# A change to a kernel

A Trainium2 kernel in raw Bass. Each change is traced through the code before it is run; then its result is given, and at the end why.

## The inputs

From the reference program:

~~~python
kernel_name = 'mk_seq_postln_d1_jaxref_r8_549e9b'
_drawn_inputs = setup_inputs
def setup_inputs(seed: int=0):
    np.random.seed(seed)
    _w = jnp.asarray
    def _L0_attn_setup():
        import jax, jax.numpy as jnp
        import numpy as np
        HEAD_NUM = 16
        NEG_BIG = 1000000.0
        key = jax.random.key(seed)
        ks = jax.random.split(key, 5)
        E = 128
        B, S = (1, 512)
        x = jax.random.normal(ks[0], (B, S, E), dtype=jnp.float32)
        W1 = jax.random.normal(ks[1], (E, 3 * E), dtype=jnp.float32) * (1.0 / np.sqrt(E))
        b1 = jax.random.normal(ks[2], (3 * E,), dtype=jnp.float32) * 0.02
        Wp = jax.random.normal(ks[3], (E, E), dtype=jnp.float32) * (1.0 / np.sqrt(E))
        bp = jax.random.normal(ks[4], (E,), dtype=jnp.float32) * 0.02
        return {'x': x, 'W1': W1, 'b1': b1, 'Wp': Wp, 'bp': bp}
    _L0_attn_in = _L0_attn_setup()
    def _L0_ffn_setup():
        import jax, jax.numpy as jnp
        import numpy as np
        DIM = 128
        def _reference_tuple_inner(x, W_r, W_k, W_v, mu_r, mu_k):
            B, T, C = x.shape
            x_prev = jnp.concatenate([jnp.zeros((B, 1, C), x.dtype), x[:, :-1, :]], axis=1)
            xr = mu_r * x + (1.0 - mu_r) * x_prev
            xk = mu_k * x + (1.0 - mu_k) * x_prev
            r = jax.nn.sigmoid(jnp.einsum('btc,dc->btd', xr, W_r))
            k = jnp.einsum('btc,dc->btd', xk, W_k)
            k_act = jnp.square(jax.nn.relu(k))
            out = r * jnp.einsum('btc,dc->btd', k_act, W_v)
            new_state = x[:, -1, :]
            return (out, new_state)
        key = jax.random.key(seed)
        ks = jax.random.split(key, 6)
        B, T, C = (8, 256, DIM)
        x = jax.random.normal(ks[0], (B, T, C), dtype=jnp.float32)
        s = 1.0 / np.sqrt(C)
        W_r = jax.random.uniform(ks[1], (C, C), jnp.float32, -s, s)
        W_k = jax.random.uniform(ks[2], (C, C), jnp.float32, -s, s)
        W_v = jax.random.uniform(ks[3], (C, C), jnp.float32, -s, s)
        mu_r = jax.random.uniform(ks[4], (C,), jnp.float32)
        mu_k = jax.random.uniform(ks[5], (C,), jnp.float32)
        return {'x': x, 'W_r': W_r, 'W_k': W_k, 'W_v': W_v, 'mu_r': mu_r, 'mu_k': mu_k}
    _L0_ffn_in = _L0_ffn_setup()
    _d = {'L0_attn_x': _L0_attn_in['x'], 'L0_attn_W1': _L0_attn_in['W1'], 'L0_attn_b1': _L0_attn_in['b1'], 'L0_attn_Wp': _L0_attn_in['Wp'], 'L0_attn_bp': _L0_attn_in['bp'], 'L0_ffn_W_r': _L0_ffn_in['W_r'], 'L0_ffn_W_k': _L0_ffn_in['W_k'], 'L0_ffn_W_v': _L0_ffn_in['W_v'], 'L0_ffn_mu_r': _L0_ffn_in['mu_r'], 'L0_ffn_mu_k': _L0_ffn_in['mu_k']}
    _x0 = _d['L0_attn_x']
    _d['L0_attn_x'] = jax.random.normal(jax.random.fold_in(jax.random.key(seed), 1), (16, 512, 128), dtype=_x0.dtype)
    del _x0
    return _d
def setup_inputs(seed=0):
    import zlib
    import numpy as np
    out = dict(_drawn_inputs(seed))
    spreads = {}
    factors = {'L0_attn_b1': 3.065, 'L0_attn_bp': 2.784, 'L0_ffn_W_r': 3.182, 'L0_ffn_mu_r': 6.298}
    for name, (base, spread) in spreads.items():
        noise = np.random.default_rng([zlib.crc32(name.encode()), seed]).standard_normal(out[name].shape)
        drawn = base * np.exp(spread * noise) if base else spread * noise
        out[name] = jnp.asarray(drawn.astype(out[name].dtype))
    for name, factor in factors.items():
        out[name] = (out[name] * factor).astype(out[name].dtype)
    return out
~~~

## The kernel

This version passes the check below. Parts that the changes do not touch are left out, as marked.

~~~python
from contextlib import ExitStack
import concourse.bass as bass
from concourse import mybir
F32 = mybir.dt.float32
BF16 = mybir.dt.bfloat16
ACT = mybir.ActivationFunctionType
ALU = mybir.AluOpType
AX_X = mybir.AxisListType.X
P = 128
BATCH, SEQ, E = 16, 512, 128
HEADS, DH = 16, 8
PAIRS = HEADS // 2
BLK = 64
NBLK = SEQ // BLK
TT = SEQ // P
CHUNKS = NBLK // 2 + 1
GROUPS = 2 * CHUNKS
QUARTET = 4
TERMS = 6 * DH
MROWS = 2
LEADING = 3 * DH
PARTS = 3
# ... lines 23 to 40 stand in the diff
def active(stage, b):
    return not is_static(b) or 0 <= b + OFFSET[stage] < BATCH
def before(stage, b):
    n = b + OFFSET[stage]
    return min(max(n, 0), BATCH) if is_static(b) else n
def spare_before(b, name=None):
    n = 0
    for stage in ("A", "S", "T", "D", "E"):
        uses = sum(s == stage for s, _ in SPARE_USES.values())
        n = n + uses * before(stage, b)
    for _, (stage, use) in sorted(SPARE_USES.items()):
        if use == name:
            break
# ... lines 54 to 59 stand in the diff
    return [(NBLK - 1 - c, 0, BLK * (NBLK - c)), (c - 1, BLK * (NBLK - c), BLK * c)]
def exp_chunk(c):
# ... lines 62 to 64 left out
def block_program(nc, x, W1, b1, Wp, bp, Wr, Wk, Wv, mu_r, mu_k, consts, out):
    with ExitStack() as ctx:
        def sb(name, shape, dt=F32):
            return ctx.enter_context(nc.sbuf_tensor(name, shape, dt))
        def ps(name, shape):
            return ctx.enter_context(nc.psum_tensor(name, shape, F32))
        def sem(name):
# ... lines 72 to 97 stand in the diff
        rowmax = sb("rowmax", [P, 2, PAIRS, NBLK])
        negmax = sb("negmax", [QUARTET * NBLK, P])
# ... lines 100 to 107 stand in the diff
        stats = sb("stats", [P, 2, TT, 6])
# ... lines 109 to 114 stand in the diff
        scaled = sb("scaled", [P, 2, SEQ])
# ... lines 116 to 123 stand in the diff
        result = sb("result", [P, TT, E])
        tps = ps("tps", [P, 2, SEQ])
        sps = ps("sps", [P, 2, 2, SEQ])
        ops = ps("ops", [P, SEQ])
        spare = ps("spare", [P, SEQ])
# ... lines 129 to 135 stand in the diff
        setup_act = sem("setup_act")
        setup_dve = sem("setup_dve")
        armed = sem("armed")
        xa_in = sem("xa_in")
        xres_in = sem("xres_in")
# ... lines 141 to 151 stand in the diff
        max_high = sem("max_high")
        max_split = sem("max_split")
# ... lines 154 to 157 left out
        masked_first = sem("masked_first")
        masked = sem("masked")
# ... lines 160 to 171 stand in the diff
        scaled_done = sem("scaled_done")
# ... lines 173 to 186 stand in the diff
            if is_static(value):
                if value > 0:
                    eng.wait_ge(semaphore, value)
            else:
                value = eng.to_reg(value)
# ... lines 192 to 197 stand in the diff
            with eng.Fori(LOOP_FROM, LOOP_TO, 2) as b:
                step(b, LOOP_FROM % 2)
# ... lines 200 to 203 left out
        @block.sync
        def _(sp):
# ... lines 206 to 211 stand in the diff
                (mus[:, 0:1], mu_r.rearrange("(n o) -> n o", o=1)),
# ... lines 213 to 224 stand in the diff
                    for qk_i, operand, order in ((0, qop, (0, 0, 1)), (1, kop, (2, 1, 2))):
                        src = d_parts[par, qk_i, hh, prs]
                        for i, part in enumerate(order):
                            sp.dma_start(operand[r + DH * i:r + DH * i + DH, par, prs, :],
# ... lines 229 to 235 stand in the diff
                wait(sp, max_out, 16 * (count + 1))
                for hh in range(2):
                    r = BLK * hh + TERMS
                    sp.dma_start(qop[r:r + MROWS, par, QUARTET * half:QUARTET * half + QUARTET, :],
                                 d_max[half, :, hh].rearrange("i r q -> i (r q)")).then_inc(max_in[half], 16)
            def step(b, par):
                other = 1 - par
                if active("S", b):
# ... lines 244 to 262 stand in the diff
                    sp.dma_start(xa[:, other], x[b + OFFSET["X"]].rearrange("(t p) e -> p t e", p=P)).then_inc(xa_in, 16)
                if active("D", b):
# ... lines 265 to 304 stand in the diff
                return nc.tensor.transpose(spare[0:QUARTET * NBLK, 0:P], src, ident)
            def tokens_by_weights(tokensT, weights):
                for t in range(TT):
                    last = nc.tensor.matmul(spare[:, P * t:P * t + P], tokensT[:, P * t:P * t + P], weights,
                                            start=True, stop=True)
                return last
            def spare_use(b, par, g, place):
# ... lines 312 to 314 left out
                wait(pe, spare_read, spare_before(b, use))
                if use == "xT":
                    wait(pe, xa_in, 16 * (before("A", b) + 1))
# ... lines 318 to 326 stand in the diff
                elif use == "max1":
                    wait(pe, s_reduced, 2 * GROUPS * (before("T", b) + 1))
                    last = rowmax_transpose(par, 1)
# ... lines 330 to 346 stand in the diff
                elif use == "gate":
                    last = tokens_by_weights(mixed[:, 0], wffT[:, 0, :])
# ... lines 349 to 351 left out
                last.then_inc(spare_written, 1)
            def t_chunk(b, par, g, i):
                n = 4 * GROUPS * before("T", b) + 4 * g + i
                half, c = divmod(g, CHUNKS)
                if c == 0 and i == 0:
                    wait(pe, max_in[half], 32 * (before("T", b) + 1))
# ... lines 358 to 366 left out
            def s_chunk(b, par, g, i):
                n = 2 * GROUPS * before("S", b) + 2 * g + i
                half, c = divmod(g, CHUNKS)
                if c == 0 and i == 0:
                    wait(pe, ops_in[half], 256 * (before("S", b) + 1))
                wait(pe, s_reduced, n - 1)
                for k in range(2):
# ... lines 374 to 381 left out
                                             skip_group_check=True)
                    for j, (a, off, w) in enumerate(blocks):
                        last = nc.tensor.matmul(sps[:, i, k, off + w - BLK:off + w], dup[:], qmask[:],
                                                start=False, stop=j == len(blocks) - 1, skip_group_check=True)
                last.then_inc(s_done, 1)
            def pv(entries, par, g):
                half, c = divmod(g, CHUNKS)
# ... lines 389 to 395 stand in the diff
                    for t in range(QUARTET):
                        last = nc.tensor.matmul(ops[32 * t:32 * t + 32, BLK * a:SEQ],
                                                vop[:, par, a, :, :, QUARTET * half + t].rearrange("k s d -> k (s d)"),
                                                probs[:, g % 2, t, off:off + w],
                                                start=c == 0, stop=c == CHUNKS - 1, skip_group_check=True)
                last.then_inc(pv_done, 1)
            def step(b, par):
                for g in range(GROUPS):
# ... lines 404 to 410 left out
                        t_chunk(b, par, g, 2)
                        t_chunk(b, par, g, 3)
                    if active("S", b):
                        s_chunk(b, 1 - par, g, 1)
                    if g == 0 and active("D", b):
                        pv(before("D", b), 1 - par, GROUPS - 1)
                    elif g > 0 and active("T", b):
                        pv(before("T", b), par, g - 1)
                    spare_use(b, par, g, 1)
            run_steps(pe, step)
# ... lines 421 to 435 stand in the diff
                    m = 2 * n + (0 if use == "max0" else 1)
# ... lines 437 to 447 stand in the diff
                    wait(act, mixed_done, 2 * n)
                    ins = nc.scalar.copy(hT[:, 1:SEQ + 1], spare[:])
                elif use == "key":
# ... lines 451 to 458 stand in the diff
                half, c = divmod(g, CHUNKS)
                if i == 0:
                    wait(act, pv_done, GROUPS * n + g - 1)
                wait(act, t_done, 4 * GROUPS * n + 4 * g + i + 1)
# ... lines 463 to 490 stand in the diff
            dve.wait_ge(vop_cleared, 1)
            for par in range(2):
# ... lines 493 to 499 stand in the diff
                order = "c (h p d) -> c h p d" if i < 2 else "c (h d p) -> c h p d"
                nc.vector.tensor_copy(
                    w1p[:, i, :].rearrange(order, h=2, d=DH),
                    w1[:].rearrange("c (p h i d) -> c i h p d", h=2, i=3, d=DH)[:, i])
                last = nc.vector.tensor_copy(
                    rowsp[:, i, :].rearrange(order, h=2, d=DH),
                    rows[:, 0:3 * E].rearrange("c (p h i d) -> c i h p d", h=2, i=3, d=DH)[:, i])
            last.then_inc(setup_dve, 1)
            dve.wait_ge(setup_dve, 1)
            dve.wait_ge(setup_act, 2)
            nc.vector.memset(half_power[:], -0.5).then_inc(armed, 1)
            def reduce_chunk(b, par, g, i):
                n = 2 * GROUPS * before("S", b) + 2 * g + i
                half, c = divmod(g, CHUNKS)
# ... lines 514 to 517 left out
                last.then_inc(s_reduced, 1)
            def layer_norm_moments(src, i, n, ready, value, done_stats, done_moments):
                wait(dve, ready, value)
                for t in range(TT):
                    last = nc.vector.bn_stats(out=stats[:, i, t, :], in_=src[:, t, :])
                last.then_inc(done_stats, 1)
# ... lines 524 to 526 left out
                last.then_inc(done_moments, 1)
            def spare_use(b, par, g, place):
                stage, use = SPARE_USES.get((g, place), (None, None))
                if stage is None or not active(stage, b):
# ... lines 531 to 546 stand in the diff
                    wait(dve, spare_written, written)
# ... lines 548 to 582 stand in the diff
            nc.gpsimd.memset(vop[:], 0.0).then_inc(vop_cleared, 1)
            pool.wait_ge(armed, 1)
            def mask_group(b, g):
                n = before("T", b)
                wait(pool, exp_done, 4 * GROUPS * n + 4 * g + 4)
                for hh in range(2):
                    if hh == 1:
                        wait(pool, masked_first, GROUPS * n + g + 1)
                    for _, off, _ in exp_chunk(g % CHUNKS):
                        v = probs[0:BLK * (hh + 1), g % 2, :, off:off + BLK]
# ... lines 593 to 638 stand in the diff
                        .then_inc(mixed_done, 1)
            def step(b, par):
# ... lines 641 to 663 stand in the diff
                        n = before("D", b)
# ... lines 665 to 686 stand in the diff
INPUTS = ["L0_attn_x", "L0_attn_W1", "L0_attn_b1", "L0_attn_Wp", "L0_attn_bp",
# ... lines 688 to 700 left out
~~~

## The check

Each version is built for the chip and then run in the instruction-level simulator with its race detector on. The run must end, and the outputs must be finite and agree with the reference within bounds. A version can fail by a data race, a semaphore race, a deadlock, NaN or inf, wrong values, a read of memory that it has not written, or a refusal by the build. The simulator fills memory that was never written with NaN and refuses most reads of bytes that still belong to an earlier tile. The race detector takes semaphore waits and drains, with what follows from them, as order. Queue order serves between TensorE's matmuls and transposes, except in the row-tile case below; on another engine it does not order a compute instruction's write after an earlier compute instruction's read, whatever the distance. It also counts as data races, when nothing orders them, two engines on one PSUM bank and 32-partition quadrant, reads included; two matmuls from different row tiles of one tiling mode into one bank and quadrant; and two Pool instructions in which different Q7 cores both read or both write the same 16 partitions, the cores being counted from each operand's start partition. A wait on an engine's compute instruction covers its earlier compute instructions. Most reads of SBUF or PSUM bytes last written under another tensor's name are refused, padding included.

## Change 1, to the kernel above

~~~diff
--- before.py
+++ after.py
@@ -23,18 +23,18 @@
 EPS = 1e-5
 MASKED = -1e30
 SCALE = DH ** -0.5
-C_IDENT, C_SUMS, C_DUP, C_MASK, C_END = 0, 128, 256, 384, 448
+C_IDENT, C_DUP, C_MASK, C_END = 0, 128, 256, 320
 OFFSET = {"X": 3, "A": 2, "S": 1, "T": 0, "D": -1, "E": -2}
 FIRST_STEP, LOOP_FROM, LOOP_TO, LAST_STEP = -3, 2, 12, 17
 SPARE_USES = {
-    (0, 0): ("T", "max1"), (0, 1): ("A", "xT"),
-    (1, 0): ("A", "q"), (1, 1): ("A", "k"),
-    (2, 0): ("E", "key"), (2, 1): ("D", "sums0"),
-    (3, 0): ("E", "gate"), (3, 1): ("D", "sums1"),
-    (4, 0): ("E", "value"), (4, 1): ("A", "v"),
-    (5, 0): ("S", "max0"),
-    (6, 0): ("D", "project"),
-    (8, 0): ("D", "hT"),
+    (0, 0): ("A", "xT"), (0, 1): ("A", "q"),
+    (1, 0): ("T", "max1"), (1, 1): ("A", "k"),
+    (2, 0): ("E", "hT"), (2, 1): ("D", "sums0"),
+    (3, 0): ("D", "sums1"), (3, 1): ("S", "v"),
+    (4, 0): ("E", "key"), (4, 1): ("E", "gate"),
+    (5, 0): ("D", "attnT"), (5, 1): ("S", "max0"),
+    (6, 0): ("E", "value"),
+    (7, 0): ("D", "project"),
 }
 def is_static(b):
     return isinstance(b, int)
@@ -54,6 +54,9 @@
         if name is not None and active(stage, b):
             n = n + 1
     return n
+def last_use(b, name):
+    stage = next(s for s, use in SPARE_USES.values() if use == name)
+    return spare_before(b - 1, name) + (1 if active(stage, b - 1) else 0)
 def max_chunk(c):
     if c == 0 or c == CHUNKS - 1:
         return [(NBLK - 1 - c, 0, BLK * (NBLK - c))]
@@ -72,26 +75,24 @@
             return ctx.enter_context(nc.semaphore(name))
         cst = sb("cst", [P, C_END])
         ident = cst[:, C_IDENT:C_IDENT + P]
-        sums_sel = cst[:, C_SUMS:C_SUMS + P]
         dup = sb("dup", [BLK, P], BF16)
         qmask = sb("qmask", [BLK, BLK], BF16)
         w1 = sb("w1", [E, 3 * E])
         w1p = sb("w1p", [E, 3, E])
         wff = sb("wff", [E, 3, E])
         wffT = sb("wffT", [E, 3, E])
-        wpp = sb("wpp", [P, 2, E])
+        wp = sb("wp", [E, E])
         rows = sb("rows", [1, 4 * E])
         rowsp = sb("rowsp", [1, 3, E])
         ones = sb("ones", [1, P])
-        bias = sb("bias", [P, 3 * E])
+        bias = sb("bias", [P, 2 * E])
+        vcol = sb("vcol", [E, 1])
         mus = sb("mus", [P, 2])
         half_power = sb("half_power", [P, TT])
         xa = sb("xa", [P, 2, TT, E])
-        xT = sb("xT", [P, SEQ])
-        qk = sb("qk", [P, 2, SEQ])
+        xT = sb("xT", [P, 2, SEQ])
         qk_rest = sb("qk_rest", [P, 2, SEQ])
         qk_parts = sb("qk_parts", [P, 2 * PARTS, SEQ], BF16)
-        vnat = sb("vnat", [P, TT, 2, DH * PAIRS])
         qop = sb("qop", [P, 2, PAIRS, SEQ], BF16)
         kop = sb("kop", [P, 2, PAIRS, SEQ], BF16)
         vop = sb("vop", [P, 2, NBLK, 4, DH, PAIRS])
@@ -100,8 +101,9 @@
         negmax_parts = sb("negmax_parts", [QUARTET * NBLK, MROWS, P], BF16)
         probs = sb("probs", [P, 2, QUARTET, SEQ])
         osum = sb("osum", [P, 2, SEQ])
-        inv = sb("inv", [P, 2, SEQ])
-        attn = sb("attn", [P, 2, SEQ])
+        inv = sb("inv", [P, 2, TT, QUARTET, 2])
+        attn = sb("attn", [P, TT, HEADS, DH])
+        attnT = sb("attnT", [E, SEQ])
         xres = sb("xres", [P, TT, E])
         xbias = sb("xbias", [P, TT, E])
         y = sb("y", [P, TT, E])
@@ -109,6 +111,7 @@
         moments = sb("moments", [P, 2, TT, 2])
         vareps = sb("vareps", [P, 2, TT])
         rstd = sb("rstd", [P, 2, TT])
+        shift = sb("shift", [P, 2, TT])
         h = sb("h", [P, 2, TT, E])
         hT = sb("hT", [P, SEQ + 1])
         step_d = sb("step_d", [P, SEQ])
@@ -116,8 +119,6 @@
         mixed = sb("mixed", [P, 2, SEQ])
         krelu = sb("krelu", [P, SEQ])
         ksq = sb("ksq", [P, SEQ])
-        egate = sb("egate", [P, SEQ])
-        egate1 = sb("egate1", [P, SEQ])
         gate = sb("gate", [P, SEQ])
         gated = sb("gated", [P, SEQ])
         z = sb("z", [P, TT, E])
@@ -129,7 +130,6 @@
         d_parts = nc.dram_tensor("d_parts", (2, 2, 2, PAIRS, DH, PARTS, SEQ), BF16, kind="Internal").ap()
         d_max = nc.dram_tensor("d_max", (2, MROWS, 2, QUARTET * NBLK, BLK), BF16, kind="Internal").ap()
         weights_in = sem("weights_in")
-        wpp_cleared = sem("wpp_cleared")
         kop_cleared = sem("kop_cleared")
         vop_cleared = sem("vop_cleared")
         setup_pe = sem("setup_pe")
@@ -141,11 +141,11 @@
         spare_written = sem("spare_written")
         spare_read = sem("spare_read")
         qk_split = sem("qk_split")
-        split_step = sem("split_step")
-        qk_copied = sem("qk_copied")
+        qk_high = sem("qk_high")
+        qk_middle = sem("qk_middle")
         parts_out = sem("parts_out")
         ops_in = [sem("ops_in0"), sem("ops_in1")]
-        vop_in = sem("vop_in")
+        vop_copied = sem("vop_copied")
         s_done = sem("s_done")
         s_reduced = sem("s_reduced")
         max_copied = sem("max_copied")
@@ -160,12 +160,13 @@
         pv_done = sem("pv_done")
         o_copied = sem("o_copied")
         inv_done = sem("inv_done")
-        attn_done = sem("attn_done")
+        attnT_copied = sem("attnT_copied")
         xbias_done = sem("xbias_done")
         stats_done = sem("stats_done")
         moments_done = sem("moments_done")
         vareps_done = sem("vareps_done")
         rstd_done = sem("rstd_done")
+        shift_done = sem("shift_done")
         h_done = sem("h_done")
         hT_copied = sem("hT_copied")
         step_done = sem("step_done")
@@ -173,14 +174,12 @@
         mixed_done = sem("mixed_done")
         krelu_done = sem("krelu_done")
         ksq_done = sem("ksq_done")
-        egate_done = sem("egate_done")
-        egate1_done = sem("egate1_done")
-        gate_done = sem("gate_done")
         z_done = sem("z_done")
         stats2_done = sem("stats2_done")
         moments2_done = sem("moments2_done")
         vareps2_done = sem("vareps2_done")
         rstd2_done = sem("rstd2_done")
+        shift2_done = sem("shift2_done")
         result_done = sem("result_done")
         stored = sem("stored")
         def wait(eng, semaphore, value, alone=True):
@@ -192,6 +191,8 @@
                 if alone:
                     eng.wait_ge(armed, 1)
                 eng.wait_ge(semaphore, value)
+        def part(i, t):
+            return qk_parts[:, t if i == 0 else 2 * PARTS - 1 - t, :]
         def run_steps(eng, step):
             for b in range(FIRST_STEP, LOOP_FROM):
                 step(b, b % 2)
@@ -206,6 +207,7 @@
             for dst, src in (
                 (cst[:], consts),
                 (w1[:], W1),
+                (wp[:], Wp),
                 (wff[:, 0, :], Wr), (wff[:, 1, :], Wk), (wff[:, 2, :], Wv),
                 (rows[:, 0:3 * E], b1.rearrange("(o n) -> o n", o=1)),
                 (rows[:, 3 * E:], bp.rearrange("(o n) -> o n", o=1)),
@@ -213,12 +215,7 @@
                 (mus[:, 1:2], mu_k.rearrange("(n o) -> n o", o=1)),
             ):
                 sp.dma_start(dst, src).then_inc(weights_in, 16)
-            sp.wait_ge(wpp_cleared, 1)
-            for half in range(2):
-                for t in range(QUARTET):
-                    r = (half * QUARTET + t) * 2 * DH
-                    sp.dma_start(wpp[32 * t:32 * t + 2 * DH, half, :], Wp[r:r + 2 * DH, :]).then_inc(weights_in, 16)
-            def load_operands(n, batch, par, half):
+            def load_operands(par, half):
                 prs = slice(QUARTET * half, QUARTET * half + QUARTET)
                 for hh in range(2):
                     r = BLK * hh
@@ -229,7 +226,7 @@
                                          src[:, :, part, :].rearrange("p d n -> d p n")).then_inc(ops_in[half], 16)
                         sp.dma_start(operand[r + LEADING:r + TERMS, par, prs, :],
                                      src.rearrange("p d t n -> (d t) p n")).then_inc(ops_in[half], 16)
-            def load_max(b, stage, par, half, count):
+            def load_max(par, half, count):
                 wait(sp, max_split, count + 1)
                 sp.dma_start(d_max[half].rearrange("i h r q -> r i h q"),
                              negmax_parts[:].rearrange("r i (h q) -> r i h q", h=2)).then_inc(max_out, 16)
@@ -244,19 +241,9 @@
                     wait(sp, parts_out, 16 * before("A", b))
                     wait(sp, t_done, 4 * GROUPS * before("T", b))
                     wait(sp, s_done, 2 * GROUPS * before("S", b))
-                    load_operands(b, None, other, 1)
+                    load_operands(other, 1)
                 if active("T", b):
-                    load_max(b, "T", par, 1, 2 * before("T", b) + 1)
-                if active("S", b):
-                    wait(sp, pv_done, GROUPS * before("T", b) + (1 if active("T", b) else 0))
-                    wait(sp, spare_read, spare_before(b))
-                    wait(sp, vop_in, 64 * before("S", b))
-                    for half in range(2):
-                        for hh in range(2):
-                            sp.dma_start(
-                                vop[BLK * hh:BLK * hh + BLK, other, :, hh].rearrange(
-                                    "k (t two) d p -> k two t (d p)", two=2)[:, half],
-                                vnat[BLK * half:BLK * half + BLK, :, hh, :]).then_inc(vop_in, 16)
+                    load_max(par, 1, 2 * before("T", b) + 1)
                 if active("X", b):
                     wait(sp, spare_written, spare_before(b, "xT") + 1 if active("A", b) else spare_before(b))
                     wait(sp, xa_in, 16 * before("X", b))
@@ -265,40 +252,41 @@
                     wait(sp, xbias_done, before("D", b))
                     sp.dma_start(xres[:], x[b + OFFSET["D"]].rearrange("(t p) e -> p t e", p=P)).then_inc(xres_in, 16)
                 if active("A", b):
-                    wait(sp, qk_split, before("A", b) + 1)
+                    wait(sp, qk_split, 2 * (before("A", b) + 1))
                     wait(sp, ops_in[0], 256 * before("A", b))
                     wait(sp, ops_in[1], 256 * before("S", b))
                     sp.dma_start(d_parts[par].rearrange("k h p d t n -> (h p d) k t n"),
                                  qk_parts[:].rearrange("r (k t) n -> r k t n", k=2)).then_inc(parts_out, 16)
                 if active("S", b):
-                    load_max(b, "S", other, 0, 2 * before("S", b))
+                    load_max(other, 0, 2 * before("S", b))
                 if active("A", b):
                     wait(sp, parts_out, 16 * (before("A", b) + 1))
                     if active("T", b):
                         wait(sp, t_done, 4 * GROUPS * before("T", b) + 4 * CHUNKS)
                     if active("S", b):
                         wait(sp, s_done, 2 * GROUPS * before("S", b) + GROUPS)
-                    load_operands(b, None, par, 0)
+                    load_operands(par, 0)
                 if active("E", b):
                     wait(sp, result_done, before("E", b) + 1)
                     sp.dma_start(out[b + OFFSET["E"]].rearrange("(t p) e -> p t e", p=P), result[:]).then_inc(stored, 16)
             sp.wait_ge(kop_cleared, 1)
-            sp.wait_ge(vop_cleared, 2)
             run_steps(sp, step)
             sp.wait_ge(stored, 16 * BATCH)
         @block.tensor
         def _(pe):
-            pe.wait_ge(weights_in, 16 * 17)
+            pe.wait_ge(weights_in, 16 * 10)
             for i in range(3):
                 last = nc.tensor.transpose(spare[:, E * i:E * i + E], wff[:, i, :], ident)
             last.then_inc(setup_pe, 1)
             pe.wait_ge(setup_act, 1)
             pe.wait_ge(setup_dve, 1)
-            for i in range(2):
-                nc.tensor.matmul(spare[:, i:i + 1], rowsp[:, i, :], ones[:, 0:1], start=True, stop=True)
-            nc.tensor.matmul(spare[:, E:2 * E], ones[:], rowsp[:, 2, :], start=True, stop=True)
-            nc.tensor.matmul(spare[:, 2 * E:3 * E], ones[:], rows[:, 3 * E:], start=True, stop=True).then_inc(setup_pe, 1)
+            for i in range(3):
+                last = nc.tensor.matmul(spare[:, i:i + 1], rowsp[:, i, :], ones[:, 0:1], start=True, stop=True)
+            last.then_inc(setup_pe, 1)
             pe.wait_ge(setup_act, 2)
+            nc.tensor.matmul(spare[:, E:2 * E], ones[:], rows[:, 3 * E:], start=True, stop=False)
+            nc.tensor.matmul(spare[:, E:2 * E], vcol[:].to_broadcast([E, P]), wp[:], start=False, stop=True)\
+                .then_inc(setup_pe, 1)
             pe.wait_ge(armed, 1)
             def rowmax_transpose(par, half):
                 src = rowmax[:, par, QUARTET * half:QUARTET * half + QUARTET, :].rearrange("p a b -> p (a b)")
@@ -318,9 +306,14 @@
                     for t in range(TT):
                         last = nc.tensor.transpose(spare[:, P * t:P * t + P], xa[:, par, t, :], ident)
                 elif use in ("q", "k"):
-                    last = nc.tensor.matmul(spare[:], w1p[:, "qk".index(use), :], xT[:], start=True, stop=True)
+                    last = nc.tensor.matmul(spare[:], w1p[:, "qk".index(use), :], xT[:, par], start=True, stop=True)
                 elif use == "v":
-                    last = tokens_by_weights(xT, w1p[:, 2, :])
+                    for a in range(NBLK):
+                        for hh in range(2):
+                            last = nc.tensor.matmul(
+                                spare[BLK * hh:BLK * hh + BLK, BLK * a:BLK * a + BLK],
+                                xT[:, 1 - par, BLK * a:BLK * a + BLK], w1p[:, 2, BLK * hh:BLK * hh + BLK],
+                                start=True, stop=True)
                 elif use == "max0":
                     wait(pe, s_reduced, 2 * GROUPS * before("S", b) + GROUPS)
                     last = rowmax_transpose(1 - par, 0)
@@ -330,17 +323,20 @@
                 elif use in ("sums0", "sums1"):
                     half = int(use[-1])
                     wait(pe, o_copied, 2 * before("D", b) + half + 1)
-                    last = nc.tensor.matmul(spare[:], sums_sel, osum[:, half, :], start=True, stop=True)
+                    for t in range(TT):
+                        last = nc.tensor.transpose(spare[:, P * t:P * t + P], osum[:, half, P * t:P * t + P], ident)
+                elif use == "attnT":
+                    wait(pe, spare_read, spare_before(b, "sums1") + 1)
+                    for t in range(TT):
+                        last = nc.tensor.transpose(spare[:, P * t:P * t + P],
+                                                   attn[:, t].rearrange("q h d -> q (h d)"), ident)
                 elif use == "project":
-                    wait(pe, attn_done, 2 * (before("D", b) + 1))
+                    wait(pe, attnT_copied, before("D", b) + 1)
+                    last = tokens_by_weights(attnT, wp[:])
+                elif use == "hT":
+                    wait(pe, h_done, before("E", b) + 1)
                     for t in range(TT):
-                        for half in range(2):
-                            last = nc.tensor.matmul(spare[:, P * t:P * t + P], attn[:, half, P * t:P * t + P],
-                                                    wpp[:, half, :], start=half == 0, stop=half == 1)
-                elif use == "hT":
-                    wait(pe, h_done, before("D", b) + 1)
-                    for t in range(TT):
-                        last = nc.tensor.transpose(spare[:, P * t:P * t + P], h[:, 1 - par, t, :], ident)
+                        last = nc.tensor.transpose(spare[:, P * t:P * t + P], h[:, par, t, :], ident)
                 elif use == "key":
                     wait(pe, mixed_done, 2 * (before("E", b) + 1))
                     last = nc.tensor.matmul(spare[:], wffT[:, 1, :], mixed[:, 1, :], start=True, stop=True)
@@ -389,7 +385,7 @@
                 if c == 0:
                     wait(pe, o_copied, 2 * entries + half)
                     if half == 0:
-                        wait(pe, vop_in, 64 * (entries + 1))
+                        wait(pe, vop_copied, entries + 1)
                 wait(pe, masked, GROUPS * entries + g + 1)
                 blocks = exp_chunk(c)
                 for a, off, w in blocks:
@@ -421,15 +417,18 @@
         @block.scalar
         def _(act):
             act.wait_ge(setup_pe, 1)
-            nc.scalar.copy(wffT[:].rearrange("p a b -> p (a b)"), spare[:, 0:3 * E]).then_inc(setup_act, 1)
+            nc.scalar.copy(wffT[:, 0:2].rearrange("p a b -> p (a b)"), spare[:, 0:2 * E])
+            nc.scalar.activation(wffT[:, 2, :], spare[:, 2 * E:3 * E], ACT.Copy, scale=0.5).then_inc(setup_act, 1)
             act.wait_ge(setup_pe, 2)
             nc.scalar.copy(bias[:, 0:2], spare[:, 0:2])
-            nc.scalar.copy(bias[:, E:3 * E], spare[:, E:3 * E]).then_inc(setup_act, 1)
-            act.wait_ge(setup_act, 2)
+            nc.scalar.copy(vcol[:], spare[:, 2:3]).then_inc(setup_act, 1)
+            act.wait_ge(setup_pe, 3)
+            nc.scalar.copy(bias[:, E:2 * E], spare[:, E:2 * E]).then_inc(setup_act, 1)
+            act.wait_ge(setup_act, 3)
             act.wait_ge(armed, 1)
             def spare_use(b, par, g, place):
                 stage, use = SPARE_USES.get((g, place), (None, None))
-                if stage is None or not active(stage, b) or use in ("v", "sums0", "sums1", "project", "value"):
+                if stage is None or not active(stage, b) or use in ("sums0", "sums1", "project", "value"):
                     return
                 n = before(stage, b)
                 if use in ("max0", "max1"):
@@ -437,11 +436,22 @@
                     wait(act, max_split, m)
                 wait(act, spare_written, spare_before(b, use) + 1)
                 if use == "xT":
-                    ins = nc.scalar.copy(xT[:], spare[:])
+                    ins = nc.scalar.copy(xT[:, par], spare[:])
+                elif use == "v":
+                    wait(act, pv_done, GROUPS * before("T", b))
+                    for hh in range(2):
+                        r = slice(BLK * hh, BLK * hh + BLK)
+                        ins = nc.scalar.copy(vop[r, 1 - par, :, hh].rearrange("k a d p -> k a (d p)"),
+                                             spare[r].rearrange("k (a r) -> k a r", a=NBLK))
+                elif use == "attnT":
+                    wait(act, spare_written, last_use(b, "project"))
+                    ins = nc.scalar.copy(attnT[:], spare[:])
                 elif use in ("q", "k"):
                     i = "qk".index(use)
-                    wait(act, qk_split, n)
-                    ins = nc.scalar.activation(qk[:, i, :], spare[:], ACT.Identity, bias=bias[:, i:i + 1])
+                    wait(act, parts_out, 16 * n)
+                    nc.scalar.activation(part(i, 0), spare[:], ACT.Identity, bias=bias[:, i:i + 1])\
+                        .then_inc(qk_high, 1)
+                    return
                 elif use in ("max0", "max1"):
                     ins = nc.scalar.activation(negmax[:], spare[0:QUARTET * NBLK, 0:P], ACT.Copy, scale=-1.0)
                 elif use == "hT":
@@ -451,8 +461,8 @@
                     wait(act, ksq_done, n)
                     ins = nc.scalar.activation(krelu[:], spare[:], ACT.Relu)
                 elif use == "gate":
-                    wait(act, egate1_done, n)
-                    ins = nc.scalar.activation(egate[:], spare[:], ACT.Exp, scale=-1.0)
+                    wait(act, spare_read, last_use(b, "value"))
+                    ins = nc.scalar.activation(gate[:], spare[:], ACT.Tanh, scale=0.5)
                 ins.then_inc(spare_read, 1)
             def exp_chunk_of(b, g, i):
                 n = before("T", b)
@@ -463,28 +473,54 @@
                 w = SEQ if c < CHUNKS - 1 else SEQ // 2
                 nc.scalar.activation(probs[:, g % 2, i, 0:w], tps[:, i % 2, 0:w], ACT.Exp, scale=SCALE)\
                     .then_inc(exp_done, 1)
-            def copy_o(n, half):
-                wait(act, attn_done, 2 * n + half - 1)
+            def copy_o(n, half, taken):
+                wait(act, spare_written, taken)
                 wait(act, pv_done, GROUPS * n + CHUNKS * (half + 1))
                 nc.scalar.copy(osum[:, half, :], ops[:]).then_inc(o_copied, 1)
+            def split_middle(b, i):
+                n = 2 * before("A", b) + i
+                wait(act, spare_read, spare_before(b, "qk"[i]) + 1)
+                nc.scalar.copy(part(i, 1), qk_rest[:, i, :]).then_inc(qk_middle, 1)
+            def normalise(i, n, src, dst, done_shift, done):
+                wait(act, done_shift, n + 1)
+                for t in range(TT):
+                    last = nc.scalar.activation(dst[:, t, :], src[:, t, :], ACT.Identity,
+                                                bias=shift[:, i, t:t + 1], scale=rstd[:, i, t:t + 1])
+                last.then_inc(done, 1)
+            def scale_steps(n):
+                wait(act, step_done, n + 1)
+                wait(act, mixed_done, 2 * n)
+                for i in range(2):
+                    nc.scalar.activation(scaled[:, i, :], step_d[:], ACT.Copy, scale=mus[:, i:i + 1])\
+                        .then_inc(scaled_done, 1)
             def step(b, par):
                 for g in range(GROUPS):
                     if active("T", b):
                         exp_chunk_of(b, g, 0)
                         exp_chunk_of(b, g, 1)
                     spare_use(b, par, g, 0)
+                    if g == 8 and active("E", b):
+                        n = before("E", b)
+                        wait(act, stored, 16 * n)
+                        normalise(1, n, z, result, shift2_done, result_done)
                     if active("T", b):
                         exp_chunk_of(b, g, 2)
                         exp_chunk_of(b, g, 3)
                     if g == 0 and active("D", b):
-                        copy_o(before("D", b), 1)
+                        copy_o(before("D", b), 1, last_use(b, "sums1"))
                     if g == CHUNKS and active("T", b):
-                        copy_o(before("T", b), 0)
+                        copy_o(before("T", b), 0, last_use(b + 1, "sums0"))
                     spare_use(b, par, g, 1)
+                    if g in (1, 2) and active("A", b):
+                        split_middle(b, g - 1)
+                    if g == 3 and active("E", b):
+                        scale_steps(before("E", b))
+                    if g == 9 and active("D", b):
+                        wait(act, z_done, before("E", b))
+                        normalise(0, before("D", b), y, h[:, 1 - par], shift_done, h_done)
             run_steps(act, step)
         @block.vector
         def _(dve):
-            nc.vector.memset(wpp[:], 0.0).then_inc(wpp_cleared, 1)
             nc.vector.memset(ones[:], 1.0)
             nc.vector.memset(kop[:], 1.0).then_inc(kop_cleared, 1)
             nc.vector.memset(hT[:, 0:1], 0.0)
@@ -493,7 +529,7 @@
                 for hh in range(2):
                     last = nc.vector.memset(vop[BLK * hh:BLK * hh + BLK, par, :, 2 + hh], 1.0)
             last.then_inc(vop_cleared, 1)
-            dve.wait_ge(weights_in, 16 * 17)
+            dve.wait_ge(weights_in, 16 * 10)
             nc.vector.tensor_copy(dup[:], cst[0:BLK, C_DUP:C_DUP + P])
             nc.vector.tensor_copy(qmask[:], cst[0:BLK, C_MASK:C_MASK + BLK])
             for i in range(3):
@@ -531,16 +567,25 @@
                     return
                 n = before(stage, b)
                 written = spare_before(b, use) + 1
-                if use == "v":
-                    wait(dve, vop_in, 64 * before("S", b) + (64 if active("S", b) else 0))
-                    wait(dve, spare_written, written)
-                    nc.vector.tensor_tensor(
-                        vnat[:].rearrange("p t h r -> p t (h r)"), spare[:].rearrange("p (t r) -> p t r", t=TT),
-                        bias[:, E:2 * E].unsqueeze(1).to_broadcast([P, TT, E]), ALU.add).then_inc(spare_read, 1)
+                if use in ("q", "k"):
+                    i = "qk".index(use)
+                    wait(dve, qk_high, 2 * n + i + 1)
+                    wait(dve, qk_split, 2 * (n - 1) + i + 1)
+                    nc.vector.scalar_tensor_tensor(qk_rest[:, i, :], spare[:], bias[:, i:i + 1], part(i, 0),
+                                                   ALU.add, ALU.subtract).then_inc(spare_read, 1)
                 elif use in ("sums0", "sums1"):
                     half = int(use[-1])
+                    if half == 0:
+                        wait(dve, attnT_copied, n)
                     wait(dve, spare_written, written)
-                    nc.vector.reciprocal(inv[:, half, :], spare[:]).then_inc(spare_read, 1)
+                    tiles = spare[:].rearrange("q (t r s h d) -> q s t r h d", t=TT, r=QUARTET, s=2, h=2)
+                    nc.vector.reciprocal(inv[:, half], tiles[:, 1, :, :, :, 0]).then_inc(inv_done, 1)
+                    wait(dve, inv_done, 2 * n + half + 1)
+                    for t in range(TT):
+                        last = nc.vector.tensor_tensor(
+                            attn[:, t, DH * half:DH * half + DH].rearrange("q (r h) d -> q r h d", h=2),
+                            tiles[:, 0, t], inv[:, half, t].unsqueeze(3).to_broadcast([P, QUARTET, 2, DH]), ALU.mult)
+                    last.then_inc(spare_read, 1)
                 elif use == "project":
                     wait(dve, xbias_done, n + 1)
                     wait(dve, h_done, n)
@@ -548,35 +593,32 @@
                     nc.vector.tensor_tensor(y[:].rearrange("p t e -> p (t e)"), spare[:],
                                             xbias[:].rearrange("p t e -> p (t e)"), ALU.add).then_inc(spare_read, 1)
                 elif use == "value":
-                    wait(dve, gate_done, n + 1)
+                    wait(dve, spare_read, spare_before(b, "gate") + 1)
                     wait(dve, z_done, n)
                     wait(dve, spare_written, written)
-                    nc.vector.tensor_tensor(gated[:], spare[:], gate[:], ALU.mult).then_inc(spare_read, 1)
-            def divide(b, half):
-                n = before("D", b)
-                wait(dve, spare_read, spare_before(b, f"sums{half}") + 1)
-                nc.vector.tensor_tensor(attn[:, half, :], osum[:, half, :], inv[:, half, :], ALU.mult)\
-                    .then_inc(attn_done, 1)
+                    nc.vector.scalar_tensor_tensor(gated[:], gate[:], 1.0, spare[:], ALU.add, ALU.mult)\
+                        .then_inc(spare_read, 1)
+            def shift_by_mean(i, n, done_rstd, done):
+                wait(dve, done_rstd, n + 1)
+                nc.vector.scalar_tensor_tensor(shift[:, i, :], moments[:, i, :, 0], -1.0, rstd[:, i, :],
+                                               ALU.mult, ALU.mult).then_inc(done, 1)
             def step(b, par):
                 for g in range(GROUPS):
                     if active("S", b):
                         reduce_chunk(b, 1 - par, g, 0)
-                    if g in (3, 4) and active("D", b):
-                        divide(b, g - 3)
-                    if g == 6 and active("E", b):
+                    if g == 7 and active("E", b):
                         layer_norm_moments(z, 1, before("E", b), z_done, before("E", b) + 1, stats2_done, moments2_done)
-                    if g == 7 and active("D", b):
+                    if g == 8 and active("D", b):
                         layer_norm_moments(y, 0, before("D", b), spare_read, spare_before(b, "project") + 1,
                                            stats_done, moments_done)
-                    if g == 4 and active("E", b):
-                        n = before("E", b)
-                        wait(dve, z_done, n)
-                        wait(dve, egate1_done, n + 1)
-                        nc.vector.reciprocal(gate[:], egate1[:]).then_inc(gate_done, 1)
+                    if g == 8 and active("E", b):
+                        shift_by_mean(1, before("E", b), rstd2_done, shift2_done)
                     spare_use(b, par, g, 0)
                     if active("S", b):
                         reduce_chunk(b, 1 - par, g, 1)
                     spare_use(b, par, g, 1)
+                    if g == 9 and active("D", b):
+                        shift_by_mean(0, before("D", b), rstd_done, shift_done)
             run_steps(dve, step)
         @block.gpsimd
         def _(pool):
@@ -593,46 +635,28 @@
                         last = nc.gpsimd.affine_select(out=v, in_=v, compare_op=ALU.is_ge, fill=0.0, base=BLK * hh,
                                                        pattern=[[0, QUARTET], [1, BLK]], channel_multiplier=-1)
                     last.then_inc((masked_first, masked)[hh], 1)
-            def split_qk(b, i):
-                n = before("A", b)
-                part = lambda t: qk_parts[:, t:2 * PARTS - t:2 * PARTS - 1 - 2 * t, :]
-                if i == 0:
-                    wait(pool, spare_read, spare_before(b, "k") + 1)
-                    wait(pool, parts_out, 16 * n)
-                    nc.gpsimd.tensor_copy(part(0), qk[:]).then_inc(split_step, 1)
-                    return
-                wait(pool, split_step, 3 * n + i)
-                if i == 1:
-                    nc.gpsimd.tensor_tensor(qk_rest[:], qk[:], part(0), ALU.subtract).then_inc(split_step, 1)
-                elif i == 2:
-                    nc.gpsimd.tensor_copy(part(1), qk_rest[:]).then_inc(split_step, 1)
-                else:
-                    nc.gpsimd.tensor_tensor(part(2), qk_rest[:], part(1), ALU.subtract).then_inc(qk_split, 1)
+            def split_low(b, i):
+                wait(pool, qk_middle, 2 * before("A", b) + i + 1)
+                nc.gpsimd.tensor_tensor(part(i, 2), qk_rest[:, i, :], part(i, 1), ALU.subtract).then_inc(qk_split, 1)
             def split_max(n, b, use):
                 wait(pool, spare_read, spare_before(b, use) + 1)
                 wait(pool, max_out, 16 * n)
-                nc.gpsimd.tensor_copy(negmax_parts[:, 0, :], negmax[:]).then_inc(max_high, 1)
+                nc.gpsimd.tensor_scalar(negmax_parts[:, 0, :], negmax[:], 1.0, 0.0, ALU.mult, ALU.add).then_inc(max_high, 1)
                 wait(pool, max_high, n + 1)
                 nc.gpsimd.tensor_tensor(negmax_parts[:, 1, :], negmax[:], negmax_parts[:, 0, :], ALU.subtract)\
                     .then_inc(max_split, 1)
-            def normalise(i, n, src, dst, done_moments, done_eps, done_rstd, done):
+            def inverse_deviation(i, n, done_moments, done_eps, done_rstd):
                 wait(pool, done_moments, n + 1)
                 nc.gpsimd.tensor_scalar(vareps[:, i, :], moments[:, i, :, 1], EPS, None, ALU.add).then_inc(done_eps, 1)
                 wait(pool, done_eps, n + 1)
                 nc.gpsimd.tensor_tensor(rstd[:, i, :], vareps[:, i, :], half_power[:], ALU.pow).then_inc(done_rstd, 1)
-                wait(pool, done_rstd, n + 1)
-                for t in range(TT):
-                    last = nc.gpsimd.tensor_scalar(dst[:, t, :], src[:, t, :], moments[:, i, t, 0:1],
-                                                   rstd[:, i, t:t + 1], ALU.subtract, ALU.mult)
-                last.then_inc(done, 1)
-            def mix(b):
-                n = before("D", b)
-                wait(pool, spare_read, spare_before(b, "hT") + 1)
-                nc.gpsimd.tensor_tensor(step_d[:], hT[:, 1:SEQ + 1], hT[:, 0:SEQ], ALU.subtract).then_inc(step_done, 1)
-                wait(pool, step_done, n + 1)
-                for i in range(2):
-                    nc.gpsimd.tensor_scalar(scaled[:, i, :], step_d[:], mus[:, i:i + 1], None, ALU.mult)\
-                        .then_inc(scaled_done, 1)
+            def mix(b, part_of_it):
+                n = before("E", b)
+                if part_of_it == "step":
+                    wait(pool, spare_read, spare_before(b, "hT") + 1)
+                    nc.gpsimd.tensor_tensor(step_d[:], hT[:, 1:SEQ + 1], hT[:, 0:SEQ], ALU.subtract)\
+                        .then_inc(step_done, 1)
+                    return
                 for i in range(2):
                     wait(pool, scaled_done, 2 * n + i + 1)
                     nc.gpsimd.tensor_tensor(mixed[:, i, :], scaled[:, i, :], hT[:, 0:SEQ], ALU.add)\
@@ -641,23 +665,18 @@
                 for g in range(GROUPS):
                     if active("T", b):
                         mask_group(b, g)
-                    if g == 0 and active("T", b):
+                    if g == 1 and active("T", b):
                         split_max(2 * before("T", b) + 1, b, "max1")
                     if g == 2 and active("E", b):
+                        mix(b, "step")
+                    if g == 3 and active("E", b):
+                        mix(b, "sum")
+                    if g == 4 and active("E", b):
                         n = before("E", b)
                         wait(pool, spare_read, spare_before(b, "key") + 1)
                         nc.gpsimd.tensor_tensor(ksq[:], krelu[:], krelu[:], ALU.mult).then_inc(ksq_done, 1)
-                    if g == 3 and active("E", b):
-                        n = before("E", b)
-                        wait(pool, spare_read, spare_before(b, "gate") + 1)
-                        nc.gpsimd.tensor_scalar(egate1[:], egate[:], 1.0, None, ALU.add).then_inc(egate1_done, 1)
-                    if g in (2, 3, 4, 5) and active("A", b):
-                        split_qk(b, g - 2)
-                    if g == 4 and active("E", b):
-                        n = before("E", b)
-                        wait(pool, spare_read, spare_before(b, "value") + 1)
-                        nc.gpsimd.tensor_tensor(z[:].rearrange("p t e -> p (t e)"), gated[:],
-                                                h[:, par].rearrange("p t e -> p (t e)"), ALU.add).then_inc(z_done, 1)
+                    if g in (2, 3) and active("A", b):
+                        split_low(b, g - 2)
                     if g == 5 and active("S", b):
                         split_max(2 * before("S", b), b, "max0")
                     if g == 5 and active("D", b):
@@ -665,22 +684,22 @@
                         wait(pool, xres_in, 16 * (n + 1))
                         wait(pool, h_done, n)
                         nc.gpsimd.tensor_tensor(xbias[:], xres[:],
-                                                bias[:, 2 * E:3 * E].unsqueeze(1).to_broadcast([P, TT, E]),
+                                                bias[:, E:2 * E].unsqueeze(1).to_broadcast([P, TT, E]),
                                                 ALU.add).then_inc(xbias_done, 1)
                     if g == 6 and active("E", b):
                         n = before("E", b)
-                        wait(pool, stored, 16 * n)
-                        normalise(1, n, z, result, moments2_done, vareps2_done, rstd2_done, result_done)
-                    if g == 7 and active("D", b):
-                        normalise(0, before("D", b), y, h[:, 1 - par], moments_done, vareps_done, rstd_done, h_done)
+                        wait(pool, spare_read, spare_before(b, "value") + 1)
+                        wait(pool, result_done, n)
+                        nc.gpsimd.tensor_tensor(z[:].rearrange("p t e -> p (t e)"), gated[:],
+                                                h[:, par].rearrange("p t e -> p (t e)"), ALU.add).then_inc(z_done, 1)
+                    if g == 7 and active("E", b):
+                        inverse_deviation(1, before("E", b), moments2_done, vareps2_done, rstd2_done)
                     if g == 8 and active("D", b):
-                        mix(b)
+                        inverse_deviation(0, before("D", b), moments_done, vareps_done, rstd_done)
             run_steps(pool, step)
 def shape_constants(np):
     c = np.zeros((P, C_END), np.float32)
     c[:, C_IDENT:C_IDENT + P] = np.eye(P)
-    for r in range(P):
-        c[r + 2 * DH if r % 32 < 2 * DH else r, C_SUMS + r] = 1.0
     c[0:BLK, C_DUP:C_DUP + P] = np.tile(np.eye(BLK), (1, 2))
     c[0:BLK, C_MASK:C_MASK + BLK] = np.triu(np.full((BLK, BLK), MASKED), 1)
     return c
~~~

### Trace

1. Hunks in order.
 - Constants: `C_SUMS` goes and `SPARE_USES` is reordered. "v" moves to stage S, "hT" to E, and "attnT" is new. `last_use` is added.
 - Buffers: `wpp`, `qk`, `vnat`, `egate` and `egate1` go. `wp`, `vcol`, `attnT` and `shift` come. `xT` gets two slots, and `inv` and `attn` take token layout.
 - Semaphores: `qk_high`, `qk_middle`, `vop_copied`, `attnT_copied`, `shift_done` and `shift2_done` come.
 - Sync: there are 10 weight loads, no `vnat` DMAs, and `qk_split` counts 2 per batch.
 - TensorE: the setup has three groups, and there are new "v", sums, "attnT" and "project" uses.
 - ScalarE: the setup has three steps, and it takes the copies of `vop` and `attnT`, the middle split, normalise, scaling and Tanh.
 - VectorE: it takes the q/k remainder, the division and the shift.
 - Pool: it keeps the low split, inverse deviation, mix sums and residual.

2. Is the weight count right? The DMAs load `cst`, `w1`, `wp`, three `wff`, two `rows` and two `mus`. That is 10, and both engines wait for `16 * 10`. It closes.

3. Setup on `spare`, the TensorE side. Three transposes raise `setup_pe` to 1. After `setup_act` 1 and `setup_dve` 1, three one-column matmuls raise it to 2. After `pe.wait_ge(setup_act, 2)` two accumulating matmuls write `spare[:, E:2 * E]` and raise it to 3. Then comes only `pe.wait_ge(armed, 1)`.

4. The ScalarE side. The wffT copies raise `setup_act` to 1. The copies into `bias[:, 0:2]` and `vcol` raise it to 2. After `act.wait_ge(setup_pe, 3)`, `nc.scalar.copy(bias[:, E:2 * E], spare[:, E:2 * E])` raises it to 3.

5. Does `armed` cover that third read? VectorE still has `dve.wait_ge(setup_act, 2)` before `nc.vector.memset(half_power[:], -0.5).then_inc(armed, 1)`. In the earlier code 2 was ScalarE's last setup count. Now 2 comes from the `vcol` copy, so `armed` can rise while the third copy has not begun.

6. Which TensorE instruction writes `spare` next? At b = -3 only stage X is active (batch 0). At b = -2 stage A is active, and (0, 0) is "xT". Its waits are `spare_read` at `spare_before(-2, "xT")` and `xa_in` 16. The first is 0, as A, S, T, D and E have no earlier batch, and a static value of 0 emits no wait.

7. Does `xa_in` 16 imply the ScalarE read? The x load at b = -3 waits for `spare_before(-3)` = 0 and `xa_in` 0, so no wait of its own is emitted. The sync queue's start-up waits are `kop_cleared` and DMA matters, not `setup_act`. No printed chain orders the copy out of `spare[:, E:2 * E]` before `nc.tensor.transpose(spare[:, P * t:P * t + P], xa[:, par, t, :], ident)`. At t = 1 the transpose writes exactly those columns, and every t is in the same bank and quadrants. The Trainium skill's PSUM page states that a TensorE write and a ScalarE read of one bank and quadrant must be ordered, and that the hardware does not arbitrate. This is an unordered pair at step -2, present on every schedule.

8. The setup values. `vcol` comes from `rowsp[:, 2, :]`, whose columns are ordered `(h d p)`. `wp` is loaded from `Wp` in natural row order, which is `(p h d)`: the old `wpp` took rows `(half * QUARTET + t) * 2 * DH` against partitions `s d`. The product `vcol` by `wp` therefore pairs the wrong channels. The v bias has a spread of about 0.061, so the projection bias is off by roughly 0.09 per column. That is a wrong-value fault if the run gets so far.

9. q and k. ScalarE writes `part(i, 0)` after `parts_out` 16n and raises `qk_high`. VectorE waits for `2 * n + i + 1`, reads the same `spare`, and raises `spare_read`, so the two reads of the bank are ordered. `qk_rest` is protected by `qk_split` at `2 * (n - 1) + i + 1`. The middle split waits for `spare_read`, and the low split for `qk_middle`. The parts land at 0, 1, 2 and 5, 4, 3, as before. It closes.

10. "v": at step b the S batch is b+1, whose `xT` was written at step b-1 in slot 1 - par, and TensorE reads `xT[:, 1 - par]`. The columns `(d p)` match `vop`. Pool's clearing reaches ScalarE through `vop_cleared`, `setup_dve` and `setup_pe`. The old reads of `vop` are covered by `pv_done` at GROUPS times `before("T", b)`. The data side closes.

11. Who raises `vop_copied`? `pv` has `wait(pe, vop_copied, entries + 1)`. The ScalarE branch sets `ins = nc.scalar.copy(vop...)` and reaches only `ins.then_inc(spare_read, 1)`. The name is new in this change, so unchanged lines cannot hold its increment, and no added line has one. At b = 0, g = 1, `pv(0, par, 0)` waits for 1 and stays there. TensorE stops for ever.

12. `attnT_copied` has the same gap. "project" waits for `before("D", b) + 1`, and the "attnT" branch also raises only `spare_read`. It would be met at b = 1, after step 11's stall.

13. Division: the transposed sums split as 4 x 2 x 2 x 8 per 128 columns, and the `s` index 1 holds the denominators. The second operand `inv` is in SBUF, so only one input is from PSUM. `inv_done` orders the reciprocal before the multiply. The data side closes.

14. Gate: `(1 + tanh(x / 2))` with `wffT[:, 2, :]` scaled by 0.5 equals the sigmoid product. The `gate` buffer is protected by `last_use(b, "value")`. Normalise uses bias -mean·rstd and scale rstd after the shift semaphore. Both close.

15. Ranking. The unordered TensorE write over ScalarE's setup read is met at step -2, with `setup_act` 3 awaited by no other engine. The missing `vop_copied` increment stalls TensorE at step 0, later in the run. The permuted bias would show only in finished outputs. The forecast is a data race on the `spare` bank, with a hang as the next most likely report.

Verdict before the run: it fails with a data race (chance of passing: 2 in 100).

### Result

The version failed with a data race.

~~~text
PsumBankConflict: PSUM bank conflict (core 0): Activation READ(spare) and the earlier PE WRITE(spare) both use PSUM bank 7, partitions 0-31, and nothing orders them: the earlier instruction is PE instruction #12 and engine Activation is only synchronized with PE instructions through #8.
Prior Instruction I-700 :  PE Matmult out=[dt.float32@spare_set+384:[[512, 128], [1, 128]]] in=[dt.float32@cst_set:[[320, 128], [1, 128]], dt.float32@xa_set+384:[[1024, 128], [1, 128]]] start_tensor_calc=True stop_tensor_calc=True is_transpose=True tile_size=(128, 128) tile_position=(0, 0)  update:S[spare_written]++1
Current Instruction I-5618 : ACT TensorCopy wait:S[setup_pe]>=3 out=[dt.float32@bias_set+128:[[256, 128], [1, 128]]] in=[dt.float32@spare_set+128:[[512, 128], [1, 128]]]  update:S[setup_act]++1
~~~

## Trying a fix

Steps 5 to 7 found it: `setup_pe` 3 is I-5618's wait, while PE #12, I-700, is synchronized only through #8. `armed` must follow `setup_act` 3. Steps 8, 11 and 12 also hold: `spare_read` already orders both copies, and `rowsp` index 2 needs natural order.

~~~diff
--- before.py
+++ after.py
@@ -146,5 +146,4 @@
         parts_out = sem("parts_out")
         ops_in = [sem("ops_in0"), sem("ops_in1")]
-        vop_copied = sem("vop_copied")
         s_done = sem("s_done")
         s_reduced = sem("s_reduced")
@@ -161,5 +160,4 @@
         o_copied = sem("o_copied")
         inv_done = sem("inv_done")
-        attnT_copied = sem("attnT_copied")
         xbias_done = sem("xbias_done")
         stats_done = sem("stats_done")
@@ -332,5 +330,4 @@
                                                    attn[:, t].rearrange("q h d -> q (h d)"), ident)
                 elif use == "project":
-                    wait(pe, attnT_copied, before("D", b) + 1)
                     last = tokens_by_weights(attnT, wp[:])
                 elif use == "hT":
@@ -385,6 +382,4 @@
                 if c == 0:
                     wait(pe, o_copied, 2 * entries + half)
-                    if half == 0:
-                        wait(pe, vop_copied, entries + 1)
                 wait(pe, masked, GROUPS * entries + g + 1)
                 blocks = exp_chunk(c)
@@ -539,9 +534,9 @@
                     w1[:].rearrange("c (p h i d) -> c i h p d", h=2, i=3, d=DH)[:, i])
                 last = nc.vector.tensor_copy(
-                    rowsp[:, i, :].rearrange(order, h=2, d=DH),
+                    rowsp[:, i, :].rearrange(order if i < 2 else "c (p h d) -> c h p d", h=2, d=DH),
                     rows[:, 0:3 * E].rearrange("c (p h i d) -> c i h p d", h=2, i=3, d=DH)[:, i])
             last.then_inc(setup_dve, 1)
             dve.wait_ge(setup_dve, 1)
-            dve.wait_ge(setup_act, 2)
+            dve.wait_ge(setup_act, 3)
             nc.vector.memset(half_power[:], -0.5).then_inc(armed, 1)
             def reduce_chunk(b, par, g, i):
@@ -576,6 +571,4 @@
                 elif use in ("sums0", "sums1"):
                     half = int(use[-1])
-                    if half == 0:
-                        wait(dve, attnT_copied, n)
                     wait(dve, spare_written, written)
                     tiles = spare[:].rearrange("q (t r s h d) -> q s t r h d", t=TT, r=QUARTET, s=2, h=2)
~~~

`armed` now follows the last setup read, with no cycle. TensorE's `max0` wait on `spare_read` counts the "v" copy before the next step's `pv`, and its "project" wait counts the `attnT` copy; VectorE's `spare_written` wait covers the old reads of `attn`. The v bias now meets matching `wp` rows. The risk is a later fault in the reordered steps that setup's race hid, likely in a left-out wait; a pass is more likely. Chance of passing: 77 in 100.

The patched version passed the check.

The pass shows that the patched version as a whole runs to its end with right values; no hunk was tested alone, and it was not run on a chip. The patch cures the race and gives up only two semaphores that nothing raised, whose waits other orders already covered. One reading in the cause is false: "PE #12, I-700, is synchronized only through #8". It is engine Activation that is synchronized with PE only through #8.

## Why change 1 failed

The deciding rule is in the message and in the Trainium skill's PSUM page: a TensorE write and a ScalarE read of one bank and quadrant must be ordered. That page says the hardware does not arbitrate, so a chip could raise an error or load a wrong `bias` (not run).

Before the change the last setup copy brought `setup_act` to 2, and TensorE's own `pe.wait_ge(setup_act, 2)` came after its last setup group. That wait and VectorE's both protected the copy.

The trace in hindsight. No step needs correction from the runs. Steps 5 to 7 decided the result. Step 7 cited the t = 1 transpose, which overlaps the copied columns; the message names t = 3, and step 7 had already put every t in the same bank.

The failing run stopped before it could show the faults of steps 8, 11 and 12, but the code bears them out. The patched version awaits neither `vop_copied` nor `attnT_copied`, and it orders `rowsp` for i = 2 as `c (p h d)`, matching the rows of `wp`. Step 6 rested on TensorE's call of `spare_use` at place 0, which is not among the printed lines; the message confirms it by naming the transpose of `xa`.

To carry over. When a change adds a setup stage that raises a semaphore further, recheck each wait that used the old final count as "setup finished". Here `armed` was raised one ScalarE copy too early for the shared PSUM bank.
